# A change to a kernel

A Trainium2 kernel in raw Bass. Each change is traced through the code before it is run; then its result is given, and at the end why.

## The inputs

From the reference program:

~~~python
kernel_name = 'mk_macaron_d1_jaxref_r4_82ab8d'
~~~

The reference program's inputs, by name, type and shape:

~~~text
L0_attn_x: float32 [8, 1024, 256]
L0_attn_w_qkv: float32 [768, 256]
L0_attn_w_gated: float32 [256, 256]
L0_attn_w_proj: float32 [256, 256]
L0_attn_gn_weight: float32 [256]
L0_attn_gn_bias: float32 [256]
L0_ffn_router_w: float32 [256, 8]
L0_ffn_w1: float32 [8, 256, 1024]
L0_ffn_w2: float32 [8, 1024, 256]
L0_ffn_bias: float32 [1, 1, 256]
~~~

## The kernel

This version passes the check below. Parts that the changes do not touch are left out, as marked.

~~~python
import numpy as np
import concourse.bass as bass
from concourse import mybir
from contextlib import ExitStack
DT = mybir.dt
ALU = mybir.AluOpType
ACT = mybir.ActivationFunctionType
AX = mybir.AxisListType
P = 128
B, T, C = 8, 1024, 256
N = B * T
NT = T // P
KC = C // P
H, D = 16, 16
HH = H // KC
E, TOPK, FF = 8, 2, 1024
# ... lines 17 to 20 left out
GE = 2 * CAP // G
# ... lines 22 to 24 left out
ROWS = N + G
# ... lines 26 to 32 stand in the diff
    for name, n in CONST_COLS.items():
# ... lines 34 to 38 left out
class Count:
    def __init__(self):
        self.n, self.shift = 0, 0
    def up(self, k=1):
        self.n += k
        return self.n + self.shift
    def enter(self, i, per):
        self.per, self.start, self.shift = per, self.n, i * per
# ... lines 47 to 49 left out
def macaron_kernel(nc, x_in, w_qkv, w_gated, w_proj, gn_w, gn_b, router_w, w1, w2, f_bias,
# ... lines 51 to 53 left out
    with ctx:
        def sb(name, shape, dt=fp32, mem=ctx):
            return mem.enter_context(nc.sbuf_tensor(name, shape, dt))
# ... lines 57 to 63 left out
        K_ = {n: cst[:, a:b] for n, (a, b) in at.items()}
        ident, before, causal, headmean = (K_[n] for n in ("ident", "before", "causal", "headmean"))
        ones = sb("ones", [P, P])
        hbias = sb("hbias", [P, C])
        gnw, gnb = sb("gnw", [P, KC]), sb("gnb", [P, KC])
        rw = sb("rw", [P, KC, E])
        wTh, wTl = sb("wTh", [P, KC, 5 * C], f32r), sb("wTl", [P, KC, 5 * C], f32r)
        W_QK, W_V, W_G, W_P = 0, 2 * C, 3 * C, 4 * C
        wraw = sb("wraw", [P, 10, C])
        zrow = sb("zrow", [P, GT, C])
# ... lines 74 to 80 stand in the diff
                                   rs=sb(n + "_rs", [P, NT]), nm=sb(n + "_nm", [P, NT]))
        lnf, lnr = stats("lnf"), stats("lnr")
        gst, gmv = sb("gst", [P, KC, NT, 6]), sb("gmv", [P, KC, 2])
        gsm, gdv = sb("gsm", [P, 8, KC]), sb("gdv", [P, KC, 2 * NT])
        dl, ex, d2 = (sb(n, [P, NT, E]) for n in ("dl", "ex", "d2"))
        key = sb("key", [P, TOPK, NT, E])
        oh = sb("oh", [P, TOPK, NT, E])
# ... lines 88 to 90 left out
        red = sb("red", [P, 4, NT])
# ... lines 92 to 109 left out
            xn_odd = yb_both[:, 0:NT, :]
# ... lines 111 to 121 stand in the diff
        ygh, ygl = sb("ygh", [P, KC, T], f32r), sb("ygl", [P, KC, T], f32r)
        bank = [ctx.enter_context(nc.psum_tensor(f"bank{i}", [P, 512], fp32)) for i in range(8)]
        S0 = sems("setup", "const vec rw zero acc_z out_z xn_z slot0 slot1 rope wraw wT wTh wTl bias memset base passed")
        RN = "x x_odd lnst lnmv lnrv lnrs lnnm xn xnst trp trp_r xT xT_r sm sm_r exp link pay scat scat1 sent stored half o"
        R = [sems(f"route{r}", RN) for r in range(2)]
        F = [sems(f"ffn{r}", "w1raw w2raw w1h w1l w2h w2l tab0 tab1 tab2 tab3 xe0 xe1 xT xh xl up gelu hh hl down y add")
             for r in range(2)]
        A = sems("attn", "x lnst lnmv lnrv lnrs lnnm xn qk qk_r v v_r t t_r roped vz qkT qm "
# ... lines 130 to 138 left out
        def _(sp):
# ... lines 140 to 161 left out
            for k in range(KC):
                half = lambda v: v[k * P:(k + 1) * P].rearrange("(p a) -> p a", a=1)
# ... lines 164 to 212 left out
            def front(b):
# ... lines 214 to 235 left out
        def _(pool):
# ... lines 237 to 264 left out
            def ffn(r):
# ... lines 266 to 278 left out
                def add(p, j, end):
                    if not end:
                        held(pool, f.y, p * GE * GT + (j + 1) * GT)
                    if not (isinstance(p, int) and p == 0 and j == 0):
                        held(pool, f.add, p * (GE * GT * 16) + j * GT * 16)
                    for t in range(GT):
                        if end:
                            held(pool, f.y, p * GE * GT + j * GT + t + 1)
                        pool.indirect_dma_start(
                            out=dst, out_offset=bass.IndirectOffsetOnAxis(ap=tabu[:, j, t, 0:1], axis=0),
                            in_=yb[j % 2][:, t, :], in_offset=None, compute_op=ALU.add,
                            bounds_check=ROWS - 1, oob_is_err=True).then_inc(f.add, 16)
# ... lines 291 to 293 left out
                gather(1, [(f.tab1, 16)])
# ... lines 295 to 304 stand in the diff
                    pair(0, False, (0, 1, 2, 3))
# ... lines 306 to 313 left out
            def gn_power(b):
                held(pool, A.grv, b + 1)
                pool.tensor_tensor(gsm[:, 3, :], gsm[:, 2, :], K_["mhalf"][:, 0:KC], ALU.pow).then_inc(A.grs, 1)
            def residual_power(b):
                power(R[1], lnr, b)
            def half_bias(b, t):
                held(pool, R[1].xn, b * NT + t + 1)
                pool.tensor_tensor(xr[:, t, :], xr[:, t, :], hbias[:], ALU.add).then_inc(R[1].half, 1)
            def rotated(b, i):
                held(pool, A.qk_r, b * NT + i + 2)
                pool.tensor_tensor(qk[:, i % 2, :], rt1[:, i % 2, :], rt2[:, i % 2, :], ALU.add).then_inc(A.roped, 1)
            def first_output(b, tail):
                held(pool, A.y_r, b * NT + 2)
                if tail is not None:
                    held(pool, A.yg, tail * KC + KC)
# ... lines 329 to 336 stand in the diff
                        if i == 0:
                            gn_power(tail)
                        if sent is not None:
# ... lines 340 to 344 left out
                        if OUT_AT[i][-1:] == (NT - 1,):
                            residual_power(tail)
                    if front is not None and STATS_AT[i][-1:] == (NT - 1,):
# ... lines 348 to 353 stand in the diff
                sequence(b + 1, b, b + 2, b - 1)
# ... lines 355 to 364 left out
        def _(pe):
            pe.wait_ge(S0.const, 16)
            def route_tile(r, b, t, xn, tr_free, tr_full):
                S = R[r]
                pe.wait_ge(S.xn, b * NT + t + 1)
                tr_free(t)
                for k in range(KC):
                    last = pe.transpose(bank[1 + t % 2][:, k * P:(k + 1) * P], xn[:, t, k * P:(k + 1) * P], ident)
                last.then_inc(tr_full(t), 1)
                if t >= 2:
                    logits(S, b, t - 2)
            def counts(r, b):
                S = R[r]
                pe.wait_ge(S.link, b * LINKS + OH_LINK)
                pe.wait_ge(S.sm_r, b * 2 + 2)
                pe.matmul(bank[7][:, 0:RT * E], before, oh[:].rearrange("p k t e -> p (k t e)"), start=True, stop=True)
                pe.matmul(bank[7][:, RT * E:2 * RT * E], ones[:], oh[:].rearrange("p k t e -> p (k t e)"), start=True, stop=True)\
                    .then_inc(S.sm, 1)
            def logits(S, b, t):
                pe.wait_ge(S.xT, b * NT + t + 1)
                if t == 0:
                    pe.wait_ge(S.sm_r, b * 2 + 1)
                for k in range(KC):
                    last = pe.matmul(bank[7][:, t * E:(t + 1) * E], xrT[:, t % 4, k, :], rw[:, k, :],
                                     start=(k == 0), stop=(k == KC - 1))
                last.then_inc(S.xT_r if t < NT - 1 else S.sm, 1)
# ... lines 391 to 400 left out
            def ffn(r):
# ... lines 402 to 411 left out
                def up(j, fj, up_free):
                    if up_free is not None:
                        pe.wait_ge(f.gelu, up_free)
                    n = 0
                    for k in range(KC):
                        w = slice(fj * P, (fj + 1) * P)
                        for a, c in ((w1h, xh), (w1h, xl), (w1l, xh)):
                            last = pe.matmul(bank[fj % 2][:], a[:, k, w], c[j % 2][:, k, :], start=(n == 0), stop=(n == 5))
                            n += 1
                    last.then_inc(f.up, 1)
# ... lines 422 to 473 left out
            c1, c2 = Count(), Count()
            shared, fulls, frees = (c1, c2), (A.v, A.t), (A.v_r, A.t_r)
            def front_tile(b, t):
                pe.wait_ge(A.xn, b * NT + t + 2)
                pe.wait_ge(frees[t % 2], shared[t % 2].up())
                for k in range(KC):
                    last = pe.transpose(bank[1 + t % 2][:, k * P:(k + 1) * P], xn_f[:, t % 4, k * P:(k + 1) * P], ident)
                last.then_inc(fulls[t % 2], 1)
            def split_product(out, x_h, x_l, w_h, w_l, weights_left=False):
                n = 0
                for k in range(KC):
                    for x, w in ((x_h, w_h), (x_h, w_l), (x_l, w_h)):
                        a, c = (w, x) if weights_left else (x, w)
                        last = pe.matmul(out, a(k), c(k), start=(n == 0), stop=(n == 3 * KC - 1))
                        n += 1
# ... lines 489 to 532 stand in the diff
                    pe.wait_ge(A.ygl, b * KC + KC)
                if nth >= 2:
# ... lines 535 to 605 stand in the diff
            sequence(B - 1, B - 2, None)
            head_means(B - 1)
            head_variances(B - 1)
            for t in range(NT):
# ... lines 610 to 619 stand in the diff
            act.sem_inc(R[0].trp_r, 2)
            def normalise(S, ln, dst, src, t):
                act.activation(dst, src[:, t, :], ACT.Identity, bias=ln.nm[:, t:t + 1], scale=ln.rs[:, t:t + 1]).then_inc(S.xn, 1)
            def evac(S, b, t, tr_full, tr_read):
                tr_full(t)
                if t >= 4:
                    act.wait_ge(S.xT_r, b * (NT - 1) + t - 3)
                act.activation(xrT[:, t % 4, :, :], bank[1 + t % 2][:, 0:KC * P].rearrange("p (k x) -> p k x", k=KC), ACT.Copy)\
                    .then_inc(S.xT, 1)
                tr_read(t)
            def exponents(S, b):
                act.wait_ge(S.link, b * LINKS + EXP_LINK)
                act.activation(ex[:], dl[:], ACT.Exp).then_inc(S.exp, 1)
# ... lines 633 to 705 left out
            c1, c2 = Count(), Count()
            shared, fulls, frees = (c1, c2), (A.v, A.t), (A.v_r, A.t_r)
# ... lines 708 to 720 left out
            def values(b, i):
                act.wait_ge(A.v, c1.up())
                dst = vz[:, i % 2, :].rearrange("p (m a y) -> p m a y", a=4, y=D)[:, :, 0:4:3, :]
                act.activation(dst, bank[1][:, 0:C].rearrange("p (m a y) -> p m a y", a=2, y=D), ACT.Copy).then_inc(A.vz, 1)
                act.wait_ge(A.vz, b * NT + i + 1)
                act.sem_inc(A.v_r, 1)
            def gate(b, half, tail):
                if half == 0 and tail is not None:
                    act.wait_ge(A.gated, tail * KC + KC)
                for n, m in enumerate((1, 0)):
                    act.wait_ge(fulls[m], shared[m].up())
                    act.activation(gT[:, m, half * 512:(half + 1) * 512], bank[1 + m][:], ACT.Silu).then_inc(A.g, 1)
                    act.wait_ge(A.g, b * 4 + half * KC + n + 1)
                    act.sem_inc(frees[m], 1)
            def head_norm(b):
                act.wait_ge(A.gaff, b + 1)
                act.wait_ge(A.moved, b + 1)
# ... lines 738 to 751 stand in the diff
            def gated_high(b):
                for k in range(KC):
                    act.wait_ge(A.gated, b * KC + k + 1)
                    act.activation(ygh[:, k, :], yg[:, k, :], ACT.Copy).then_inc(A.ygh, 1)
            def residual_norm(b, t):
                if t == 0:
# ... lines 758 to 779 stand in the diff
                        gate(b, GATE_AT.index(i), tail)
                    if tail is not None:
# ... lines 782 to 785 left out
                        if i == CHOICE_STEP:
                            exponents(R[1], tail)
# ... lines 788 to 799 stand in the diff
                    front_norm(0, t)
# ... lines 801 to 810 stand in the diff
            sequence(B - 1, B - 2, None)
            output(B - 1, NT - 1)
            head_norm(B - 1)
            gated_high(B - 1)
            for t in range(NT + 1):
                if t < NT:
# ... lines 817 to 822 left out
        def _(dve):
            def tile_stats(S, ln, x, t):
                dve.bn_stats(ln.st[:, t, :], x[:, t, :]).then_inc(S.lnst, 1)
            def norm_stats(S, ln, b):
# ... lines 827 to 837 left out
            def norm_shift(S, ln, b):
                dve.wait_ge(S.lnrs, b + 1)
                dve.scalar_tensor_tensor(ln.nm[:], ln.mv[:, 0], -0.5, ln.rs[:], ALU.mult, ALU.mult).then_inc(S.lnnm, 1)
            te = [P, NT, E]
            over_t = lambda a: a.unsqueeze(1).to_broadcast(te)
            over_e = lambda a: a.unsqueeze(2).to_broadcast(te)
            def steps(S, b, before):
                n = [before]
                def did(ins):
                    ins.then_inc(S.link, 1)
                    n[0] += 1
                def after(step):
                    assert step <= n[0]
# ... lines 851 to 864 stand in the diff
                did(dve.scalar_tensor_tensor(key[:, 0], dl[:], 0.0, over_t(K_["revexp"]), ALU.is_ge, ALU.mult))
                after(3)
                did(dve.tensor_reduce(sel[:, 0, 0:NT], key[:, 0], AX.X, ALU.max))
# ... lines 868 to 877 left out
                after(9)
                did(dve.tensor_reduce(sel[:, 0, NT:RT], key[:, 1], AX.X, ALU.max))
# ... lines 880 to 885 stand in the diff
                dve.wait_ge(S.exp, b + 1)
                did(dve.tensor_reduce(red[:, 2, :], ex[:], AX.X, ALU.add))
# ... lines 888 to 895 stand in the diff
                after(OH_LINK + 1)
                did(dve.reciprocal(red[:, 3, :], red[:, 2, :]))
# ... lines 898 to 901 left out
                dve.tensor_tensor(pos[:], ahead, by_t(cnt[:]), ALU.subtract).then_inc(S.sm_r, 1)
                kt = lambda a: a.rearrange("p (k t) -> p k t", k=TOPK)
# ... lines 904 to 909 stand in the diff
                after(OH_LINK + 9)
                did(dve.tensor_tensor(base[:], base[:], scn[:, :, :, NT - 1], ALU.add))
# ... lines 912 to 915 left out
            def entries(r, b, q):
                S = R[r]
                did, after, n = steps(S, b, PLACE_LINK)
# ... lines 919 to 980 left out
            def ffn(r):
# ... lines 982 to 1024 left out
                with dve.Fori(1, NP - 1) as p:
                    pair(p, False)
# ... lines 1027 to 1033 stand in the diff
                    if t == 0:
                        dve.wait_ge(A.x, b * 16 + 16)
# ... lines 1036 to 1038 left out
            def front_low(b, t):
                dve.wait_ge(A.f, b * NT + t + 1)
                s = slice(t * P, (t + 1) * P)
                dve.tensor_tensor(xnl[:, :, s], bank[1 + t % 2][:, 0:C].rearrange("p (k x) -> p k x", k=KC), xnh[:, :, s].bitcast(fp32),
                                  ALU.subtract).then_inc(A.fl, 1)
                dve.wait_ge(A.fl, b * NT + t + 1)
                dve.sem_inc((A.v_r, A.t_r)[t % 2], 1)
            def rotate(b, i):
                dve.wait_ge(A.qk, b * NT + i + 1)
                two = lambda a: a.rearrange("p (c w) -> p c w", w=2)
                dve.tensor_tensor(rt1[:, i % 2, :], bank[0][:], rope[:, i % NT, 0, :], ALU.mult)
# ... lines 1050 to 1059 stand in the diff
                    dve.bn_stats(gst[:, k, i, :], yT[:, k, i * P:(i + 1) * P] if i else y0[:, k, :]).then_inc(A.gst, 1)
            def norm_steps(b, before):
                n = [before]
                def link(ins):
                    ins.then_inc(A.glink, 1)
                    n[0] += 1
                    dve.wait_ge(A.glink, b * GLINKS + n[0])
                return link
            def channels(b):
                link = norm_steps(b, 0)
# ... lines 1070 to 1072 left out
                dve.tensor_scalar(gmv[:, :, 0], gsm[:, 7, :], 1.0 / (2 * NT), None, ALU.mult).then_inc(A.gmv, 1)
                dve.wait_ge(A.gmv, b + 1)
                link(dve.tensor_tensor(gdv[:], part[:, :, :, 1], gmv[:, :, 0:1].to_broadcast([P, KC, 2 * NT]), ALU.subtract))
                link(dve.tensor_tensor(gdv[:], gdv[:], gdv[:], ALU.mult))
                link(dve.scalar_tensor_tensor(gdv[:], gdv[:], P / 2.0, part[:, :, :, 2], ALU.mult, ALU.add))
                dve.tensor_reduce(gmv[:, :, 1], gdv[:], AX.X, ALU.add).then_inc(A.gst2, 1)
# ... lines 1079 to 1092 stand in the diff
                link(dve.tensor_tensor(gsm[:, 4, :], gsm[:, 3, :], gnw[:], ALU.mult))
                link(dve.tensor_tensor(gsm[:, 5, :], gsm[:, 0, :], gsm[:, 4, :], ALU.mult))
                dve.tensor_tensor(gsm[:, 6, :], gnb[:], gsm[:, 5, :], ALU.subtract).then_inc(A.gaff, 1)
            def gating(b):
                for k in range(KC):
                    dve.wait_ge(A.yg, b * KC + k + 1)
                    if k == 0:
                        dve.wait_ge(A.g, b * 4 + 4)
                    dve.tensor_tensor(yg[:, k, :], yg[:, k, :], gT[:, k, :], ALU.mult).then_inc(A.gated, 1)
            def gated_low(b):
                for k in range(KC):
                    dve.wait_ge(A.ygh, b * KC + k + 1)
                    dve.tensor_tensor(ygl[:, k, :], yg[:, k, :], ygh[:, k, :].bitcast(fp32), ALU.subtract).then_inc(A.ygl, 1)
            def residual(b, t, nth):
# ... lines 1107 to 1109 left out
                dve.tensor_tensor(xr[:, t, :], xr[:, t, :], bank[3 + nth % 2][:, 0:C], ALU.add).then_inc(R[1].o, 1)
            def residual_stats(b, t):
                dve.wait_ge(R[1].o, b * NT + t + 1)
                tile_stats(R[1], lnr, xr, t)
            def residual_entries(b):
# ... lines 1115 to 1129 stand in the diff
                        norm_shift(A, lnf, front)
# ... lines 1131 to 1173 stand in the diff
                        if i == GATING_STEP:
# ... lines 1175 to 1188 left out
            for t in range(NT):
# ... lines 1190 to 1195 stand in the diff
            sequence(B - 1, B - 2, None)
# ... lines 1197 to 1207 left out
            norm_shift(R[1], lnr, B - 1)
            choices(1, B - 1)
# ... lines 1210 to 1216 stand in the diff
ROUTE_AT = ((), (), (), (), (0, 1, 2, 3), (4, 5, 6, 7), (), ())
# ... lines 1218 to 1228 stand in the diff
def shape_constants():
    p = np.arange(P)
# ... lines 1231 to 1234 left out
    def put(name, a):
        c[:, at[name][0]:at[name][1]] = a
    head = p // D
    put("ident", np.eye(P))
    put("before", p[:, None] < p[None, :])
    put("causal", p[:, None] <= p[None, :])
    same = head[:, None] == head[None, :]
# ... lines 1242 to 1248 stand in the diff
    put("slotbase", (E * CAP + np.arange(RT) // NT * (E * CAP))[None, :])
    put("mhalf", -0.5)
    put("ids", np.arange(NT)[None, :] * P + p[:, None])
    half = np.arange(0, D, 2, dtype=np.float32)
# ... lines 1253 to 1256 left out
    scale = vec[None, :] ** ((t.astype(np.float64) - T // 2) / 512.0)[:, None]
# ... lines 1258 to 1282 left out
~~~

## The check

Each version is built for the chip and then run in the instruction-level simulator with its race detector on. The run must end, and the outputs must be finite and agree with the reference within bounds. A version can fail by a data race, a semaphore race, a deadlock, NaN or inf, wrong values, a read of memory that it has not written, or a refusal by the build. The simulator fills memory that was never written with NaN and refuses most reads of bytes that still belong to an earlier tile.

## Change 1, to the kernel above

~~~diff
--- before.py
+++ after.py
@@ -26,7 +26,7 @@
 EPS = 1e-5
 BIG = 1.0e6
 RT = TOPK * NT
-CONST_COLS = dict(ident=P, before=P, causal=P, headmean=P, stateblk=C, headsel=HH, decay=KC,
+CONST_COLS = dict(ident=P, before=P, causal=P, headmean=P, stateblk=C, pairsel=2, decay=KC,
                   revexp=E, restart=RT * E, slotbase=RT, mhalf=RT, ids=NT)
 def const_at():
     at, out = 0, {}
@@ -74,7 +74,7 @@
         xb = sb("xb", [P, NT, C])
         xr = sb("xr", [P, NT, C])
         xn_r = sb("xn_r", [P, NT, C])
-        xrT = sb("xrT", [P, 4, KC, P])
+        xrT = sb("xrT", [P, NT, KC, P])
         vz = sb("vz", [P, 2, H * 2 * D])
         def stats(n):
             return Names(st=sb(n + "_st", [P, NT, 6]), mv=sb(n + "_mv", [P, 5, NT]), rv=sb(n + "_rv", [P, NT]),
@@ -111,11 +111,11 @@
         rope = sb("rope", [P, NT, 2, 2 * C])
         xnh, xnl = sb("xnh", [P, KC, T], f32r), sb("xnl", [P, KC, T], f32r)
         qk = sb("qk", [P, 2, 2 * C])
-        qkT = sb("qkT", [P, 2 * KC, P])
-        qm = sb("qm", [P, KC, HH, P])
-        aw = sb("aw", [P, 4, 4, P])
+        qkT = sb("qkT", [P, 2, 2 * KC, P])
+        qm = sb("qm", [P, 2, KC, 2, P])
+        aw = sb("aw", [P, 4, KC, 2, P])
         rt1, rt2 = sb("rt1", [P, 2, 2 * C]), sb("rt2", [P, 2, 2 * C])
-        state, stmp = sb("state", [P, KC, P]), sb("stmp", [P, KC, P])
+        state, stmp = sb("state", [P, 2, KC, P]), sb("stmp", [P, KC, P])
         xn_f = sb("xn_f", [P, 4, C])
         gT, yT, yg = sb("gT", [P, KC, T]), sb("yT", [P, KC, T]), sb("yg", [P, KC, T])
         y0 = sb("y0", [P, KC, P])
@@ -295,10 +295,10 @@
                 gather(2, [(f.tab2, 16), (f.xT, 1)])
                 def pair(p, last, late):
                     for j in range(GE):
+                        add(p, j, last and j == GE - 1)
                         g3 = j + 3
                         if not (last and g3 >= GE):
                             gather(g3 % GE, [(tabs[g3 % GE], p * 16 + 16 * (g3 // GE) + 16), (f.xT, p * GE + j + 2)])
-                        add(p, j, last and j == GE - 1)
                         if late and late[j] is not None:
                             scatter(r, late[j], late[j] if r == 0 else 0, SECOND)
                 if r == 0:
@@ -329,8 +329,8 @@
                 pool.tensor_copy(yT[:, :, 0:P], y0[:]).then_inc(A.moved, 1)
             def sequence(b, tail, front, sent):
                 for i in range(NT):
-                    if i + 1 < NT or front is not None:
-                        rotated(b, i + 1)
+                    if i + 2 < NT or front is not None:
+                        rotated(b, i + 2)
                     if i == 1:
                         first_output(b, tail)
                     if tail is not None:
@@ -348,6 +348,7 @@
                         power(A, lnf, front)
             power(A, lnf, 0)
             rotated(0, 0)
+            rotated(0, 1)
             sequence(0, None, 1, None)
             sequence(1, 0, 2, None)
             with pool.Fori(1, B - 2) as b:
@@ -489,44 +490,64 @@
                 return last
             def w_parts(first, n):
                 return (lambda k: wTh[:, k, first:first + n]), (lambda k: wTl[:, k, first:first + n])
+            def tile_parts(i):
+                s = slice(i % NT * P, (i % NT + 1) * P)
+                return (lambda k: xnh[:, k, s]), (lambda k: xnl[:, k, s])
             def project(b, i):
-                s = slice(i % NT * P, (i % NT + 1) * P)
-                x_parts = (lambda k: xnh[:, k, s]), (lambda k: xnl[:, k, s])
                 pe.wait_ge(A.fl, b * NT + i + 1)
                 pe.wait_ge(A.qk_r, b * NT + i + 1)
-                split_product(bank[0][:], *x_parts, *w_parts(W_QK, 2 * C)).then_inc(A.qk, 1)
+                split_product(bank[0][:], *tile_parts(i), *w_parts(W_QK, 2 * C)).then_inc(A.qk, 1)
+            def project_values(b, i):
+                pe.wait_ge(A.fl, b * NT + i + 1)
                 pe.wait_ge(A.v_r, c1.up())
-                split_product(bank[1][:, 0:C], *x_parts, *w_parts(W_V, C)).then_inc(A.v, 1)
+                split_product(bank[1][:, 0:C], *tile_parts(i), *w_parts(W_V, C)).then_inc(A.v, 1)
             def gate(half):
                 s = slice(half * 512, (half + 1) * 512)
                 x_parts = (lambda k: xnh[:, k, s]), (lambda k: xnl[:, k, s])
                 for m in (1, 0):
                     pe.wait_ge(frees[m], shared[m].up())
                     split_product(bank[1 + m][:], *x_parts, *w_parts(W_G + m * P, P), True).then_inc(fulls[m], 1)
-            def scores(b, i, q):
-                half, four = q % 2, q // 2
-                if half == 0:
-                    pe.wait_ge(A.qm, (b * NT + i) * 2 + four + 1)
-                pe.wait_ge(A.aw, (b * NT + i) * 4 + q + 1)
-                pe.matmul(bank[3 + half][:], qkT[:, KC + half, :], qm[:, half, four * 4:four * 4 + 4, :].rearrange("p m x -> p (m x)"),
-                          start=True, stop=True).then_inc(A.sc, 1)
-            def attend(b, i, q):
-                half, four = q % 2, q // 2
-                pe.wait_ge(A.aw, (b * NT + i) * 4 + q + 3)
-                for m in (0, 2, 1, 3):
-                    h = half * HH + four * 4 + m
-                    r = 32 * ((four * 4 + m) // 2)
-                    last = pe.matmul(bank[5][r:r + 32, half * P:(half + 1) * P], vz[:, i % 2, h * 32:(h + 1) * 32],
-                                     aw[:, q, m, :], start=False, stop=(m % 2 == 1), skip_group_check=True)
-                if q == 3:
-                    last.then_inc(A.y, 1)
+            def scores(b, i):
+                pe.wait_ge(A.qm, b * NT + i + 1)
+                for half in range(KC):
+                    for r in range(4):
+                        rows = slice(r * 32, (r + 1) * 32)
+                        last = pe.matmul(bank[SCORE_BANKS[r]][:, half * 2 * P:(half + 1) * 2 * P], qkT[rows, i % 2, KC + half, :],
+                                         qm[rows, i % 2, half, :, :].rearrange("p m x -> p (m x)"), start=True, stop=True)
+                        if half == KC - 1:
+                            last.then_inc(A.sc, 1)
+            def memory(b, i):
+                pe.wait_ge(A.stt, b * NT + i + 1)
+                pe.wait_ge(A.st_r, b * NT + i + 2)
+                for k in range(KC):
+                    pe.matmul(bank[5][:, k * P:(k + 1) * P], state[:, i % 2, k, :], qkT[:, i % 2, k, :],
+                              start=(k == 0), stop=False, skip_group_check=True)
+            def attend(b, i):
+                pe.wait_ge(A.aw, (b * NT + i) * 4 + 4)
+                for half in range(KC):
+                    for par in range(2):
+                        for r in range(4):
+                            h = half * HH + r * 2 + par
+                            last = pe.matmul(bank[5][r * 32:(r + 1) * 32, half * P:(half + 1) * P], vz[:, i % 2, h * 32:(h + 1) * 32],
+                                             aw[:, r, half, par, :], start=False, stop=(par == 1), skip_group_check=True)
+                last.then_inc(A.y, 1)
+            def new_state(b, i):
+                pe.wait_ge(A.vz, b * NT + i + 1)
+                pe.wait_ge(A.st_r, b * NT + i + 1)
+                pe.wait_ge(A.y_r, b * NT + i + 1)
+                for k in range(KC):
+                    v = vz[:, i % 2, k * HH * 32:(k + 1) * HH * 32].rearrange("p (m x) -> p m x", x=64)
+                    v = v.rearrange("p m (a y) -> p m a y", y=16)[:, :, 0:4:3, :]
+                    last = pe.matmul(bank[5][:, (2 + k) * P:(3 + k) * P], qk[:, i % 2, C + k * P:C + (k + 1) * P], v, start=True, stop=True)
+                last.then_inc(A.st, 1)
             def head_means(b):
                 pe.wait_ge(A.gmv, b + 1)
-                pe.wait_ge(R[1].sm_r, b * 2 + 1)
-                pe.matmul(bank[7][:, 0:KC], headmean, gmv[:, :, 0], start=True, stop=True).then_inc(A.gs, 1)
+                pe.wait_ge(A.v_r, c1.up())
+                pe.matmul(bank[1][:, 0:KC], headmean, gmv[:, :, 0], start=True, stop=True).then_inc(A.gs, 1)
             def head_variances(b):
                 pe.wait_ge(A.gs_r, b + 1)
-                pe.matmul(bank[7][:, 0:KC], headmean, gsm[:, 1, :], start=True, stop=True).then_inc(A.gs, 1)
+                pe.wait_ge(A.v_r, c1.up())
+                pe.matmul(bank[1][:, 0:KC], headmean, gsm[:, 1, :], start=True, stop=True).then_inc(A.gs, 1)
             def out_tile(b, t, nth):
                 s = slice(t * P, (t + 1) * P)
                 if t == 0:
@@ -535,71 +556,77 @@
                     pe.wait_ge(R[1].o, b * NT + t - 1)
                 split_product(bank[3 + nth % 2][:, 0:C], lambda k: ygh[:, k, s], lambda k: ygl[:, k, s], *w_parts(W_P, C)).then_inc(A.out, 1)
             def residual_route(b, t):
-                if t == 0:
-                    pe.wait_ge(A.grv, b + 1)
-                route_tile(1, b, t, xn_r, lambda t: pe.wait_ge(frees[t % 2], shared[t % 2].up()), lambda t: fulls[t % 2])
+                pe.wait_ge(R[1].xn, b * NT + t + 1)
+                pe.wait_ge(frees[t % 2], shared[t % 2].up())
+                for k in range(KC):
+                    last = pe.transpose(bank[1 + t % 2][:, k * P:(k + 1) * P], xn_r[:, t, k * P:(k + 1) * P], ident)
+                last.then_inc(fulls[t % 2], 1)
+            def residual_logits(b):
+                pe.wait_ge(R[1].xT, b * NT + NT)
+                pe.wait_ge(A.v_r, c1.up())
+                for t in range(NT):
+                    for k in range(KC):
+                        last = pe.matmul(bank[1][:, t * E:(t + 1) * E], xrT[:, t, k, :], rw[:, k, :], start=(k == 0), stop=(k == KC - 1))
+                last.then_inc(R[1].sm, 1)
+            def residual_counts(b):
+                pe.wait_ge(R[1].link, b * LINKS + OH_LINK)
+                pe.wait_ge(A.v_r, c1.up())
+                flat = oh[:].rearrange("p k t e -> p (k t e)")
+                pe.matmul(bank[1][:, 0:RT * E], before, flat, start=True, stop=True)
+                pe.matmul(bank[1][:, RT * E:2 * RT * E], ones[:], flat, start=True, stop=True).then_inc(R[1].sm, 1)
             def turn(b, i):
                 pe.wait_ge(A.roped, b * NT + i + 1)
                 pe.wait_ge(A.t_r, c2.up())
                 for n in range(2 * KC):
                     last = pe.transpose(bank[2][:, n * P:(n + 1) * P], qk[:, i % 2, n * P:(n + 1) * P], ident)
                 last.then_inc(A.t, 1)
+            def tiles_between(tail, front, i, n):
+                for kind, t in fillers(tail, front, i, n):
+                    if kind == "route":
+                        residual_route(tail, t)
+                    else:
+                        front_tile(front, t)
             def sequence(b, tail, front):
                 for i in range(NT):
-                    more = i + 1 < NT or front is not None
-                    if more:
-                        project(b, i + 1)
-                    if tail is not None and i == 1:
-                        head_variances(tail)
+                    if tail is not None:
+                        if i == 1:
+                            head_variances(tail)
+                        if i == CHOICE_STEP:
+                            residual_logits(tail)
+                        if OUT_AT[i]:
+                            for n, t in enumerate(OUT_AT[i]):
+                                out_tile(tail, t, n)
+                            pe.wait_ge(R[1].o, tail * NT + OUT_AT[i][-1] + 1)
+                    scores(b, i)
+                    if i + 1 < NT or front is not None:
+                        turn(b, i + 1)
+                    new_state(b, i)
+                    if i + 1 < NT or front is not None:
+                        project_values(b, i + 1)
+                    if i + 2 < NT or front is not None:
+                        project(b, i + 2)
                     if i in GATE_AT:
                         gate(GATE_AT.index(i))
-                    pe.wait_ge(A.vz, b * NT + i + 1)
-                    pe.wait_ge(A.st_r, b * NT + i + 1)
-                    for k in range(KC):
-                        v = vz[:, i % 2, k * HH * 32:(k + 1) * HH * 32].rearrange("p (m x) -> p m x", x=64)
-                        v = v.rearrange("p m (a y) -> p m a y", y=16)[:, :, 0:4:3, :]
-                        last = pe.matmul(bank[6][:, k * P:(k + 1) * P], qk[:, i % 2, C + k * P:C + (k + 1) * P], v, start=True, stop=True)
-                    last.then_inc(A.st, 1)
-                    if tail is not None and OUT_AT[i]:
-                        for n, t in enumerate(OUT_AT[i]):
-                            out_tile(tail, t, n)
-                        pe.wait_ge(R[1].o, tail * NT + OUT_AT[i][-1] + 1)
-                    scores(b, i, 0)
-                    scores(b, i, 1)
-                    pe.wait_ge(A.stt, b * NT + i + 1)
-                    pe.wait_ge(A.y_r, b * NT + i + 1)
-                    for k in range(KC):
-                        last = pe.matmul(bank[5][:, k * P:(k + 1) * P], state[:, k, :], qkT[:, k, :],
-                                         start=(k == 0), stop=False, skip_group_check=True)
+                    tiles_between(tail, front, i, 0)
                     if tail is not None and i == 0:
                         head_means(tail)
+                    memory(b, i)
+                    tiles_between(tail, front, i, 1)
+                    attend(b, i)
+                    tiles_between(tail, front, i, 2)
                     if tail is not None and i == CHOICE_STEP:
-                        counts(1, tail)
-                    for q in range(4):
-                        if more and q == (3 if ROUTE_AT[i] or FRONT_AT[i] else 2):
-                            turn(b, i + 1)
-                        attend(b, i, q)
-                        if q < 2:
-                            scores(b, i, q + 2)
-                        if tail is not None:
-                            for t in behind(ROUTE_AT[i], q):
-                                residual_route(tail, t)
-                        if front is not None:
-                            for t in behind(FRONT_AT[i], q):
-                                front_tile(front, t)
-                    if tail is not None:
-                        if ROUTE_AT[i][-1:] == (NT - 1,):
-                            for t in range(NT - 2, NT):
-                                logits(R[1], tail, t)
+                        residual_counts(tail)
             pe.wait_ge(F[0].y, NG * GT)
             for t in range(NT):
                 front_tile(0, t)
             project(0, 0)
+            project_values(0, 0)
+            project(0, 1)
             turn(0, 0)
             sequence(0, None, 1)
             with pe.Fori(0, B - 2) as i:
-                for c in shared:
-                    c.enter(i, BANK_USES)
+                for c, uses in zip(shared, BANK_USES):
+                    c.enter(i, uses)
                 sequence(i + 1, i, i + 2)
             for c in shared:
                 c.leave(B - 2)
@@ -610,10 +637,9 @@
                 out_tile(B - 1, t, t)
             for t in range(NT):
                 residual_route(B - 1, t)
-            for t in range(NT - 2, NT):
-                logits(R[1], B - 1, t)
-            counts(1, B - 1)
-            pe.wait_ge(R[1].sm_r, 2 * B + 1)
+            residual_logits(B - 1)
+            residual_counts(B - 1)
+            pe.wait_ge(A.v_r, c1.up())
             ffn(1)
         @block.scalar
         def _(act):
@@ -738,14 +764,22 @@
                 for k in range(KC):
                     act.activation(yg[:, k, :], yT[:, k, :], ACT.Identity, bias=gsm[:, 6, k:k + 1], scale=gsm[:, 4, k:k + 1])\
                         .then_inc(A.yg, 1)
-            def queries(four):
-                for m in range(4 * four, 4 * four + 4):
-                    last = act.activation(qm[:, :, m, :], qkT[:, 0:KC, :], ACT.Copy, scale=K_["headsel"][:, m:m + 1])
+            def queries(b, i):
+                act.wait_ge(A.t, c2.up())
+                full = bank[2][:].rearrange("p (n x) -> p n x", x=P)
+                act.activation(qkT[:, i % 2, :, :], full, ACT.Copy).then_inc(A.qkT, 1)
+                for par in range(2):
+                    last = act.activation(qm[:, i % 2, :, par, :], full[:, 0:KC, :], ACT.Copy, scale=K_["pairsel"][:, par:par + 1])
                 last.then_inc(A.qm, 1)
+                act.wait_ge(A.qkT, b * NT + i + 1)
+                act.wait_ge(A.qm, b * NT + i + 1)
+                act.sem_inc(A.t_r, 1)
             def output(b, i, tail=None):
                 act.wait_ge(A.y, b * NT + i + 1)
                 if i == 0 and tail is not None:
                     act.wait_ge(A.moved, tail + 1)
+                if i == 1 and tail is not None:
+                    act.wait_ge(A.yg, tail * KC + KC)
                 dst = yT[:, :, i * P:(i + 1) * P] if i else y0[:]
                 act.activation(dst, bank[5][:, 0:C].rearrange("p (k x) -> p k x", k=KC), ACT.Copy)\
                     .then_inc(A.y_r, 1)
@@ -758,22 +792,20 @@
                     act.wait_ge(R[1].lnnm, b + 1)
                 normalise(R[1], lnr, xn_r[:, t, :], xr, t)
             def residual_evac(b, t):
-                evac(R[1], b, t, lambda t: act.wait_ge(fulls[t % 2], shared[t % 2].up()),
-                     lambda t: (act.wait_ge(R[1].xT, b * NT + t + 1), act.sem_inc(frees[t % 2], 1)))
+                act.wait_ge(fulls[t % 2], shared[t % 2].up())
+                act.activation(xrT[:, t, :, :], bank[1 + t % 2][:, 0:KC * P].rearrange("p (k x) -> p k x", k=KC), ACT.Copy)\
+                    .then_inc(R[1].xT, 1)
+                act.wait_ge(R[1].xT, b * NT + t + 1)
+                act.sem_inc(frees[t % 2], 1)
             def sequence(b, tail, front):
                 for i in range(NT):
-                    act.wait_ge(A.t, c2.up())
-                    act.activation(qkT[:, :, :], bank[2][:].rearrange("p (n x) -> p n x", x=P), ACT.Copy).then_inc(A.qkT, 1)
-                    act.wait_ge(A.qkT, b * NT + i + 1)
-                    act.sem_inc(A.t_r, 1)
-                    queries(0)
                     if i:
                         output(b, i - 1, tail)
                     elif tail is not None:
                         output(tail, NT - 1)
                     if i + 1 < NT or front is not None:
+                        queries(b, i + 1)
                         values(b, i + 1)
-                    queries(1)
                     if tail is not None and i == 1:
                         head_norm(tail)
                     if i in GATE_AT:
@@ -788,12 +820,11 @@
                     if front is not None:
                         for t in FRONT_AT[i]:
                             front_norm(front, t)
-                    for q in range(3):
-                        if tail is not None:
-                            for t in behind(ROUTE_AT[i], q):
+                    for n in range(3):
+                        for kind, t in fillers(tail, front, i, n):
+                            if kind == "route":
                                 residual_evac(tail, t)
-                        if front is not None:
-                            for t in behind(FRONT_AT[i], q):
+                            else:
                                 front_evac(front, t)
             for t in range(NT + 2):
                 if t < NT:
@@ -801,10 +832,11 @@
                 if t >= 2:
                     front_evac(0, t - 2)
             values(0, 0)
+            queries(0, 0)
             sequence(0, None, 1)
             with act.Fori(0, B - 2) as i:
-                for c in shared:
-                    c.enter(i, BANK_USES)
+                for c, uses in zip(shared, BANK_FILLS):
+                    c.enter(i, uses)
                 sequence(i + 1, i, i + 2)
             for c in shared:
                 c.leave(B - 2)
@@ -851,14 +883,9 @@
                     dve.wait_ge(S.link, b * LINKS + step)
                 return did, after, n
             def choices(r, b):
+                read_logits(r, b)
                 S = R[r]
-                did, after, n = steps(S, b, 0)
-                logit = bank[7][:, 0:NT * E].rearrange("p (t e) -> p t e", e=E)
-                dve.wait_ge(S.sm, b * 2 + 1)
-                did(dve.tensor_reduce(red[:, 0, :], logit, AX.X, ALU.max))
-                after(1)
-                dve.tensor_tensor(dl[:], logit, over_e(red[:, 0, :]), ALU.subtract).then_inc(S.sm_r, 1)
-                dve.wait_ge(S.sm_r, b * 2 + 2)
+                did, after, n = steps(S, b, 1)
                 did(dve.tensor_scalar(dl[:], dl[:], -87.0, None, ALU.max))
                 assert n[0] == EXP_LINK
                 after(2)
@@ -880,6 +907,17 @@
                 after(10)
                 did(dve.tensor_tensor(oh[:, 1], key[:, 1], over_e(sel[:, 0, NT:RT]), ALU.is_equal))
                 assert n[0] == OH_LINK
+            def read_logits(r, b):
+                S = R[r]
+                did, after, n = steps(S, b, 0)
+                logit = bank[SMALL_BANK[r]][:, 0:NT * E].rearrange("p (t e) -> p t e", e=E)
+                dve.wait_ge(S.sm, b * 2 + 1)
+                did(dve.tensor_reduce(red[:, 0, :], logit, AX.X, ALU.max))
+                after(1)
+                dve.tensor_tensor(dl[:], logit, over_e(red[:, 0, :]), ALU.subtract).then_inc(S.sm_r, 1)
+                dve.wait_ge(S.sm_r, b * 2 + 2)
+                if r == 1:
+                    dve.sem_inc(A.v_r, 1)
             def places(r, b):
                 S = R[r]
                 did, after, n = steps(S, b, OH_LINK)
@@ -888,8 +926,8 @@
                 after(OH_LINK)
                 did(dve.tensor_tensor(key[:], oh[:], ex[:].unsqueeze(1).to_broadcast([P, TOPK, NT, E]), ALU.mult))
                 dve.wait_ge(S.sm, b * 2 + 2)
-                ahead = bank[7][:, 0:RT * E].rearrange("p (k t e) -> p k t e", k=TOPK, t=NT)
-                whole = bank[7][:, RT * E:2 * RT * E].rearrange("p (k t e) -> p k t e", k=TOPK, t=NT)
+                ahead = bank[SMALL_BANK[r]][:, 0:RT * E].rearrange("p (k t e) -> p k t e", k=TOPK, t=NT)
+                whole = bank[SMALL_BANK[r]][:, RT * E:2 * RT * E].rearrange("p (k t e) -> p k t e", k=TOPK, t=NT)
                 flat = lambda a: a.rearrange("p k e t -> p (k e t)")
                 by_t = lambda a: a.rearrange("p k e t -> p k t e")
                 did(dve.tensor_copy(by_t(cnt[:]), whole))
@@ -904,6 +942,8 @@
                 after(OH_LINK + 6)
                 did(dve.tensor_tensor(kt(sel[:, 2, :]), kt(sel[:, 1, :]), red[:, 3, :].unsqueeze(1).to_broadcast([P, TOPK, NT]), ALU.mult))
                 dve.wait_ge(S.sm_r, b * 2 + 3)
+                if r == 1:
+                    dve.sem_inc(A.v_r, 1)
                 did(dve.tensor_tensor(pos[:], pos[:], by_t(scn[:]), ALU.add))
                 after(OH_LINK + 8)
                 did(dve.tensor_tensor(pos[:], pos[:], base[:].unsqueeze(2).to_broadcast([P, TOPK, NT, E]), ALU.add))
@@ -1027,7 +1067,6 @@
                 pair(NP - 1, True)
             ffn(0)
             dve.sem_inc(A.qk_r, 1)
-            dve.sem_inc(A.aw, 2)
             dve.sem_inc(A.st_r, 1)
             def front_stats(b, tiles):
                 for t in tiles:
@@ -1050,10 +1089,22 @@
                 dve.tensor_tensor(two(rt2[:, i % 2, :])[:, :, 0], two(bank[0][:])[:, :, 1], two(rope[:, i % NT, 1, :])[:, :, 0], ALU.mult)
                 dve.tensor_tensor(two(rt2[:, i % 2, :])[:, :, 1], two(bank[0][:])[:, :, 0], two(rope[:, i % NT, 1, :])[:, :, 1], ALU.mult)\
                     .then_inc(A.qk_r, 1)
-            def mask(b, i, q):
-                dve.wait_ge(A.sc, (b * NT + i) * 4 + q + 1)
-                dve.tensor_tensor(aw[:, q], bank[3 + q % 2][:].rearrange("p (m x) -> p m x", m=4),
+            def mask(b, i, r):
+                dve.wait_ge(A.sc, (b * NT + i) * 4 + r + 1)
+                dve.tensor_tensor(aw[:, r].rearrange("p h m x -> p (h m) x"), bank[SCORE_BANKS[r]][:].rearrange("p (m x) -> p m x", m=4),
                                   causal.unsqueeze(1).to_broadcast([P, 4, P]), ALU.mult).then_inc(A.aw, 1)
+            def carry(b, i):
+                nb = b * NT + i
+                dve.wait_ge(A.st, nb + 1)
+                dve.tensor_tensor(stmp[:], bank[5][:, C:2 * C].rearrange("p (k x) -> p k x", k=KC),
+                                  K_["stateblk"].rearrange("p (k x) -> p k x", k=KC), ALU.mult).then_inc(A.st_r, 1)
+                dve.wait_ge(A.st_r, nb + 2)
+                if i + 1 < NT:
+                    dve.wait_ge(A.stt, nb + 1)
+                    for k in range(KC):
+                        last = dve.scalar_tensor_tensor(state[:, (i + 1) % 2, k, :], state[:, i % 2, k, :], K_["decay"][:, k:k + 1],
+                                                        stmp[:, k, :], ALU.mult, ALU.add)
+                    last.then_inc(A.stt, 1)
             def channel_stats(b, i):
                 dve.wait_ge(A.y_r, b * NT + i + 2)
                 for k in range(KC):
@@ -1079,14 +1130,17 @@
             def about_head(b):
                 link = norm_steps(b, 4)
                 dve.wait_ge(A.gs, b * 2 + 1)
-                link(dve.tensor_copy(gsm[:, 0, :], bank[7][:, 0:KC]))
+                link(dve.tensor_copy(gsm[:, 0, :], bank[1][:, 0:KC]))
+                dve.sem_inc(A.v_r, 1)
                 link(dve.tensor_tensor(gsm[:, 1, :], gmv[:, :, 0], gsm[:, 0, :], ALU.subtract))
                 link(dve.tensor_tensor(gsm[:, 1, :], gsm[:, 1, :], gsm[:, 1, :], ALU.mult))
                 dve.wait_ge(A.gst2, b + 1)
                 dve.scalar_tensor_tensor(gsm[:, 1, :], gmv[:, :, 1], 1.0 / T, gsm[:, 1, :], ALU.mult, ALU.add).then_inc(A.gs_r, 1)
             def head_variance(b):
                 dve.wait_ge(A.gs, b * 2 + 2)
-                dve.tensor_scalar(gsm[:, 2, :], bank[7][:, 0:KC], EPS, None, ALU.add).then_inc(A.grv, 1)
+                dve.tensor_scalar(gsm[:, 2, :], bank[1][:, 0:KC], EPS, None, ALU.add).then_inc(A.grv, 1)
+                dve.wait_ge(A.grv, b + 1)
+                dve.sem_inc(A.v_r, 1)
             def affine(b):
                 link = norm_steps(b, 7)
                 dve.wait_ge(A.grs, b + 1)
@@ -1115,15 +1169,16 @@
                 entries(1, b, 0)
                 dve.wait_ge(R[1].xnst, b * 16 + 16)
             def sequence(b, tail, front):
-                dve.memset(state[:], 0.0).then_inc(A.state0, 1)
+                dve.memset(state[:, 0], 0.0).then_inc(A.state0, 1)
                 dve.wait_ge(A.state0, b + 1)
                 dve.sem_inc(A.stt, 1)
                 for i in range(NT):
-                    nb = b * NT + i
                     if tail is not None:
                         if i == 0:
                             channel_stats(tail, NT - 1)
                             channels(tail)
+                        if i == 1:
+                            head_variance(tail)
                         if i == CHOICE_STEP:
                             choices(1, tail)
                     if front is not None and FRONT_AT[i][:1] == (0,):
@@ -1131,43 +1186,24 @@
                     if tail is not None:
                         for n, t in enumerate(OUT_AT[i]):
                             residual(tail, t, n)
-                    if i + 1 < NT or front is not None:
-                        rotate(b, i + 1)
-                    if tail is not None:
-                        if i == 1:
-                            head_variance(tail)
-                    mask(b, i, 0)
-                    mask(b, i, 1)
+                    for r in range(4):
+                        mask(b, i, r)
+                    carry(b, i)
+                    if i + 2 < NT or front is not None:
+                        rotate(b, i + 2)
                     if tail is not None:
                         if i == 1:
                             affine(tail)
                         if NORM_AT[i][:1] == (0,):
                             norm_shift(R[1], lnr, tail)
-                        for t in OUT_AT[i][:4]:
+                        for t in OUT_AT[i]:
                             residual_stats(tail, t)
-                    mask(b, i, 2)
-                    if tail is not None:
-                        for t in OUT_AT[i][4:]:
-                            residual_stats(tail, t)
-                    if front is not None:
-                        for t in behind(FRONT_AT[i], 0):
-                            front_low(front, t)
-                    mask(b, i, 3)
-                    if front is not None:
-                        for t in behind(FRONT_AT[i], 1) + behind(FRONT_AT[i], 2):
-                            front_low(front, t)
-                    if tail is not None and OUT_AT[i][-1:] == (NT - 1,):
-                        norm_stats(R[1], lnr, tail)
-                    dve.wait_ge(A.st, nb + 1)
-                    dve.tensor_tensor(stmp[:], bank[6][:, 0:C].rearrange("p (k x) -> p k x", k=KC),
-                                      K_["stateblk"].rearrange("p (k x) -> p k x", k=KC), ALU.mult).then_inc(A.st_r, 1)
-                    dve.wait_ge(A.st_r, nb + 2)
-                    if i + 1 < NT:
-                        dve.wait_ge(A.stt, nb + 1)
-                        for k in range(KC):
-                            last = dve.scalar_tensor_tensor(state[:, k, :], state[:, k, :], K_["decay"][:, k:k + 1], stmp[:, k, :],
-                                                            ALU.mult, ALU.add)
-                        last.then_inc(A.stt, 1)
+                        if OUT_AT[i][-1:] == (NT - 1,):
+                            norm_stats(R[1], lnr, tail)
+                    for n in range(3):
+                        for kind, t in fillers(tail, front, i, n):
+                            if kind == "front":
+                                front_low(front, t)
                     if tail is not None:
                         if i == 0:
                             about_head(tail)
@@ -1190,6 +1226,7 @@
                 front_low(0, t)
             dve.wait_ge(S0.rope, NT * 16)
             rotate(0, 0)
+            rotate(0, 1)
             sequence(0, None, 1)
             with dve.Fori(0, B - 2) as i:
                 sequence(i + 1, i, i + 2)
@@ -1210,7 +1247,9 @@
             places(1, B - 1)
             residual_entries(B - 1)
             ffn(1)
-GATE_AT = (5, 6)
+SCORE_BANKS = (3, 4, 6, 7)
+SMALL_BANK = (7, 1)
+GATE_AT = (2, 4)
 GATING_STEP = 1
 OUT_AT = ((), (), (), tuple(range(NT)), (), (), (), ())
 NORM_AT = ((), (), (), (), (0, 1, 2, 3, 4, 5), (6, 7), (), ())
@@ -1218,11 +1257,15 @@
 BIAS_AT = ((), (), (), (), (), (0, 1, 2, 3), (4, 5, 6, 7), ())
 CHOICE_STEP = 6
 SENT_AT = ((), (0, 1, 2), (3, 4, 5), (6, 7, 8), (9, 10, 11), (12, 13, 14, 15), (), ())
-STATS_AT = ((0, 1, 2, 3), (), (), (), (4, 5, 6, 7), (), (), ())
-FRONT_AT = ((), (), (), (), (), (), (0, 1, 2, 3), (4, 5, 6, 7))
-def behind(tiles, q):
-    return tiles[2 * q:2 * q + 2]
-BANK_USES = NT + 2 + NT // 2 + NT // 2
+STATS_AT = ((0, 1, 2, 3), (), (4, 5, 6, 7), (), (), (), (), ())
+FRONT_AT = ((), (), (), (), (), (0,), (1, 2, 3, 4), (5, 6, 7))
+def fillers(tail, front, i, n):
+    tiles = [("route", t) for t in ROUTE_AT[i] if tail is not None]
+    tiles += [("front", t) for t in FRONT_AT[i] if front is not None]
+    return (tiles[0:2], tiles[2:3], tiles[3:])[n]
+SMALL_USES = 4
+BANK_FILLS = (NT + 2 + NT // 2 + NT // 2,) * 2
+BANK_USES = (BANK_FILLS[0] + SMALL_USES, BANK_FILLS[1])
 EXP_LINK, OH_LINK, PLACE_LINK, LINKS = 2, 11, 23, 30
 GLINKS = 9
 LN_STEPS = 5
@@ -1242,7 +1285,7 @@
     put("headmean", same / D)
     decay = np.stack([gamma[k * HH + head] ** P for k in range(KC)], 1)
     put("stateblk", np.concatenate([same * decay[:, k:k + 1] for k in range(KC)], 1))
-    put("headsel", head[:, None] == np.arange(HH)[None, :])
+    put("pairsel", head[:, None] % 2 == np.arange(2)[None, :])
     put("decay", decay)
     put("revexp", (E - np.arange(E))[None, :])
     put("restart", (np.arange(RT * E) % NT != 0)[None, :])
~~~

### Trace

1. Hunks in order.
- `CONST_COLS`: `headsel=HH` becomes `pairsel=2`.
- Tiles: `xrT` 4→NT slots; `qkT`, `qm` and `state` get 2 slots; `qm` holds 2 parities; `aw` is `[P,4,KC,2,P]`.
- Pool `pair`: `add` goes before `gather`. Pool `sequence`: `rotated(b, i + 2)`, plus a prologue `rotated(0, 1)`.
- PE: `project` splits into qk (bank 0) and values (bank 1). Scores go by 32-row tiles to banks 3, 4, 6, 7. New state goes to bank 5 columns 256:512. Head sums, logits and counts of route 1 go to bank 1 under `A.v_r`.
- ACT: `queries` reads bank 2; there are a new `A.yg` wait in `output`, a new `residual_evac` and `BANK_FILLS`.
- DVE: `read_logits`, `SMALL_BANK`, `sem_inc(A.v_r, 1)` at four places, `mask` by r, `carry`, `rotate(b, i + 2)`, and `sem_inc(A.aw, 2)` removed.
- Tables: `GATE_AT` (2,4), `STATS_AT`, `FRONT_AT`, `fillers`, `BANK_USES`.

2. Space. `xrT` adds 4096 bytes, `qkT` 2048, `state` 1024. `qm` goes from 2·8·128 to 2·2·2·128 floats, minus 4096; `aw` is unchanged; the constants lose 24. Net growth is 3048 bytes per partition. The total rests on lines left out.

3. Do the bank 1 counts balance? PE `c1` in a loop trip: values 8, gate 2, even route tiles 4, even front tiles 4, plus `head_means`, `head_variances`, `residual_logits`, `residual_counts`: 22 = 18 + `SMALL_USES`. PE `c2`: turns 8, gate 2, odd tiles 8 = 18. The small uses raise `gs` or `sm`, not `A.v`, so ACT counts 18 fills on each, as in `BANK_FILLS`. The frees of bank 1 are 18 from ACT or `front_low` plus 4 on DVE (`about_head`, `head_variance`, `read_logits`, `places`). Each PE wait needs every earlier free, so no mix of increments can meet it early. The counts agree.

4. Is each DVE free after its read? `about_head`: `link` waits on `glink` before `sem_inc`. `head_variance` waits `A.grv, b + 1`. `read_logits` waits `S.sm_r, b * 2 + 2`. `places` waits `b * 2 + 3`, raised by the subtract that reads `ahead`; the copy of `whole` precedes it and feeds its `cnt`. Closed.

5. Scores. r=0..3 use rows 0, 32, 64, 96 and write banks 3, 4, 6, 7; the TensorE page allows those row starts. The PSUM page warns that two row tiles must not write one bank at once; here a bank always takes the same r, and both halves are disjoint columns, 0:256 and 256:512. The second `start=True` clears bits, not data, and nothing accumulates. `A.sc` rises at half 1, after the last write of that bank. Rewrite at i+1: `attend(b, i)` waited `(b*NT+i)*4+4`, so all four masks have read. Dropping the initial 2 on `A.aw` fits this count. `out_tile` in banks 3 and 4 is fenced by the wait on `R[1].o` before `scores`.

6. Layout. `pairsel` keeps head%2 == par, so row group r with par is head 2r+par in the half. `mask` maps bank columns (half, par, x) to `aw[:, r, half, par]`; `attend` uses `h = half * HH + r * 2 + par` with output rows 32r. These agree.

7. Bank 5 bits. Does `start=True` in `new_state` break the y accumulation? PE order is `new_state(i)`, `memory(i)`, `attend(i)`. `memory` k=0 clears the bank, k=1 overwrites on clear bits, and attend adds on set bits. No start falls between `memory` and `attend` in bank 5; fillers use banks 1 and 2. The cleared columns 256:512 keep their data and are already read.

8. Bank 5 collisions. `new_state(i)` waits `A.y_r, b*NT+i+1`, so `output(i-1)` has read. `memory(i)` waits `A.st_r, b*NT+i+2`, raised by `carry(i)`'s read. `output(i)` waits `A.y`, later than both. No two engines overlap.

9. Rings of two.
- `qk` slot i%2 is read by `new_state(i)` and rewritten by `rotated(b, i + 2)`. Pool waits on `qk_r` from DVE `rotate(i+2)`, which follows `carry(i)`'s wait on `A.st`. Ordered.
- `rt1`: `rotate(i+2)` waits `A.qk`; PE `project(i+2)` follows `turn(i+1)`, which waited `roped`, so `rotated(i)` is finished.
- `qkT`, `qm`, `vz`: ACT rewrites slot (i+1)%2 after `output(i-1)` waited `A.y` of i-1, after all PE readers of that slot. At i=0 it is `output(tail, NT - 1)`, slot 1.
- `state`: `carry(i)` writes slot (i+1)%2, last read by `memory(i-1)`, which precedes `new_state(i)` on PE. The memset of slot 0 follows `A.st` of tile 7, later than `memory(6)`. Slot 1 is written by `carry(0)` before `memory(1)`. `stt` is 1+7 per batch, as waited.

10. `xrT` with NT slots: rewriting at the next i=4 waits on a transpose issued after `residual_logits`, and TensorE matmuls complete in program order. Logits wait `b * NT + NT` on `xT`; with NT slots no slot is rewritten within a batch, so the dropped `xT_r` is not needed.

11. `xnh`/`xnl`. Gates at i=2 and 4 finish on PE before front tile 0 at i=5, so the overwrite is safe. Does gate 1 at i=4 have tile 7? `project(b, 6)` only waits `fl` for tiles 0..6. But tile 7's `front_low` waits its own `fl` before raising `t_r`, and every later bank 2 use counts that free. Closed. `project(b, 8)` at i=6 needs front tile 0, made at i=5; `project(b, 9)` at i=7 needs tile 1, made at i=6.

12. `gT` is written from i=2; `gate` half 0 waits `A.gated` for the tail, which DVE raises at step 1. `output(b, 1)` overwrites `yT` only after the new wait on `A.yg`; tile 0 goes to `y0`, and Pool's move also waits `A.yg`.

13. Deadlock, i=0: PE scores, turn, `new_state`, values, project, then `head_means` waits on `channels`, which needs only ACT `output(tail, 7)`. i=1: `head_variances` needs `gs_r` from the end of DVE step 0; Pool's `gn_power` sits in step 0 after `rotated(b, 2)`; `affine` and `head_norm` follow. i=4: norms need `norm_shift`, which follows `rotate(6)`; `project(6)` precedes the fillers. i=6: fillers 1,2 then 3 then 4; `carry(6)` precedes `front_low`, and `front_low` frees the banks for 3 and 4; `residual_counts` comes after them. The place where the DVE `sequence` calls `places` is left out; a call at the end of step 6 fits, one behind `rotate(b, 9)` in step 7 would block `project_values(b, 8)`. The printed lines show no cycle.

14. FFN. Gathers 0, 1, 2 are issued early; `add(j)` waits y of j and then gather j+3 is issued. `xe` has two buffers, and `up(j)` needs only gather j. The PE order of the transpose of j+3 against down j is left out; nothing printed makes y(j) depend on gather j+3.

15. Ending: `wait_ge(A.v_r, c1.up())` covers the read of counts in bank 1 before `ffn(1)`. Banks 3, 4, 6, 7 were released by masks and `R[1].o`.

16. No fault follows from the printed lines. The riskiest new access is the new state beside y in bank 5, closed by `pe.wait_ge(A.st_r, b * NT + i + 2)` and by `new_state` preceding `memory`. The remaining risk is a cycle through left-out lines (`places`, PE's FFN order) or space. The forecast is a pass.

Verdict before the run: it passes the check (chance of passing: 75 in 100).

### Result

The version passed the check. It also gave the right result on a Trainium2 chip.

## Why change 1 passed

A near version deadlocked:

~~~text
DeadlockException: Deadlock detected!
simulate(): machine quiescent with 6 timeline(s) still parked — deadlock:
  Core 0: ACT waits for PE, PE waits for ACT.
  The program has branches, so an instruction said to be still to come may never run.
  Core 0: ACT is stuck at I-10837 (Activation, kernel.py:750): attn_v (Sem219) is 21 and must be >= 23. PE I-5928 (Matmult, kernel.py:488) adds 1 on each pass of its loop, and PE is stuck in that loop at I-6060; 34 more instructions would add to it.
[cut]
~~~

From that version to this one (the hunks that bear on the fault; 2 others are left out):

~~~diff
--- before.py
+++ after.py
@@ -796,6 +798,4 @@
                 act.wait_ge(R[1].xT, b * NT + t + 1)
                 act.sem_inc(frees[t % 2], 1)
-            def small_use():
-                c1.up()
             def sequence(b, tail, front):
                 for i in range(NT):
@@ -804,6 +804,4 @@
                     elif tail is not None:
                         output(tail, NT - 1)
-                    if tail is not None and i in (1, CHOICE_STEP):
-                        small_use()
                     if i + 1 < NT or front is not None:
                         queries(b, i + 1)
@@ -829,6 +827,4 @@
                             else:
                                 front_evac(front, t)
-                        if tail is not None and (i, n) in ((0, 0), (CHOICE_STEP, 1)):
-                            small_use()
             for t in range(NT + 2):
                 if t < NT:
@@ -840,5 +836,5 @@
             sequence(0, None, 1)
             with act.Fori(0, B - 2) as i:
-                for c, uses in zip(shared, BANK_USES):
+                for c, uses in zip(shared, BANK_FILLS):
                     c.enter(i, uses)
                 sequence(i + 1, i, i + 2)
@@ -847,6 +843,4 @@
             sequence(B - 1, B - 2, None)
             output(B - 1, NT - 1)
-            small_use()
-            small_use()
             head_norm(B - 1)
             gated_high(B - 1)
@@ -1271,5 +1265,6 @@
     return (tiles[0:2], tiles[2:3], tiles[3:])[n]
 SMALL_USES = 4
-BANK_USES = (NT + 2 + NT // 2 + NT // 2 + SMALL_USES, NT + 2 + NT // 2 + NT // 2)
+BANK_FILLS = (NT + 2 + NT // 2 + NT // 2,) * 2
+BANK_USES = (BANK_FILLS[0] + SMALL_USES, BANK_FILLS[1])
 EXP_LINK, OH_LINK, PLACE_LINK, LINKS = 2, 11, 23, 30
 GLINKS = 9
~~~

Bank 1 now serves two kinds of use. Values, gate and even route and front tiles raise `A.v` for ACT. The four small uses (`head_means`, `head_variances`, `residual_logits`, `residual_counts`) raise `A.gs` or `R[1].sm` and are read by DVE. PE must therefore count 22 frees per loop trip on `A.v_r`, while ACT may count only 18 fills on `A.v`. `zip(shared, BANK_FILLS)` on ACT keeps this right, beside `BANK_USES` on PE.

The near version made ACT count small uses as well, through `small_use()`. Recounted on the first batch with a tail: front tiles 4, `values(0, 0)` 1, and batch 0 gives 8 + 2 + 4, so 19. `values` at i=0 is fill 20. Two calls of `small_use()` follow, one at (0, 0) and one at i=1, so the next `values` waits for 23, while PE has made fill 21. That is the message's "is 21 and must be >= 23". ACT never makes that `values`, and PE stops in turn. The cut message does not show which wait holds PE; by the order of the printed code it is likely the wait on `A.vz` in `new_state` of tile 2, which that same `values` would raise.

The deciding rule comes from the code: a waiter's target may count only increments made on that semaphore. The message confirms the numbers.

The trace in hindsight. The forecast was right. Step 3 decided it: "The small uses raise `gs` or `sm`, not `A.v`, so ACT counts 18 fills on each", against 22 uses on PE. Recounted, 8 + 2 + 4 + 4 is 18, and four small uses give 22. Step 2 left the space total open, and step 13 left open where DVE calls `places`, both on left-out lines. Step 14 rested on left-out lines for the PE order in the FFN. The pass settles that the kernel fits and that no cycle arises from these.

To carry over. When a shared PSUM bank gains uses read by another engine, count its "full" and "free" semaphores separately: each waiter's target and per-trip loop shift must include only uses that raise that very semaphore.
